# A change to a kernel

A Trainium2 kernel in raw Bass. Each change is traced through the code before it is run; then its result is given, and at the end why.

## The inputs

The reference program's inputs, by name, type and shape:

~~~text
x: float32 [2, 2048, 512]
cond_1024: float32 [2, 512]
L0_cond_Wx: float32 [512, 512]
L0_cond_Wh: float32 [512, 512]
L0_cond_b: float32 [512]
L0_ffn_w1: float32 [2048, 512]
L0_ffn_b1: float32 [2048]
L0_ffn_w2: float32 [512, 2048]
L0_ffn_b2: float32 [512]
~~~

## The kernel

This version passes the check below. Parts that the changes do not touch are left out, as marked.

~~~python
from contextlib import ExitStack
import concourse.bass as bass
from concourse import mybir
ALU = mybir.AluOpType
ACT = mybir.ActivationFunctionType
F32 = mybir.dt.float32
BF16 = mybir.dt.bfloat16
F16 = mybir.dt.float16
U16 = mybir.dt.uint16
I16 = mybir.dt.int16
I32 = mybir.dt.int32
AX_X = mybir.AxisListType.X
AX_XY = mybir.AxisListType.XY
AX_XYZ = mybir.AxisListType.XYZ
P = 128
BATCH, T, D, F = 2, 2048, 512, 2048
KT = D // P
FT = F // P
COLS = P
CHUNKS = COLS // BATCH
STEPS = T // CHUNKS
# ... lines 22 to 24 left out
assert FIXED % 4 == 0 and STEPS % 2 == 0
# ... lines 26 to 29 left out
GTOK = 512
NTOK = BATCH * T
GROUPS = NTOK // GTOK
SLOTS_PER_GROUP = GTOK // COLS
FIRST_GROUP = (STEPS - GUESS) // SLOTS_PER_GROUP
assert FIRST_GROUP * SLOTS_PER_GROUP == STEPS - GUESS == FIXED
X_ORDER = tuple((i + FIRST_GROUP) % GROUPS for i in range(GROUPS))
HALF = GTOK // 2
# ... lines 38 to 42 left out
    step = STEPS - GUESS + (n - GUESS_FROM) // 2
    return step if n >= GUESS_FROM and (n - GUESS_FROM) % 2 == 0 and step < STEPS else None
KEPT, SPILL = 4, 3
LAST = 4
HELD = (8, 9, 10, 11)
PLACE = {0: 0, 1: 1, 2: 2, 3: 3, 5: 0, 6: 1, 7: 2}
SPILLED = (5, 6, 7)
TURNS = (1, 5, 6, 7, 3, 0, 2, LAST)
TOKENS = (5, 3, 6, 4, 7, 0, 1, 2)
def tokens(g):
    return TOKENS[g]
STORED_AT = {1: 1, 5: 0, 6: 3, 7: 0, 3: 3, 0: 0, 2: 2}
Q_SLOT = {6: 5, 7: 4, 3: 0, 0: 1, 2: 2, LAST: 6}
AHEAD = 2
assert GROUPS == KEPT + SPILL + 1
QUARTERS = 4
PAIRS = FT // 2
# ... lines 60 to 69 stand in the diff
ROW_BANK, COUNT_BANK = 7, 7
BESIDE_FIX = {4: (0, 3), 5: (3, 6), 6: (6, 9), 7: (9, 12), 8: (12, 15), 9: (15, 18),
              10: (18, 20), 11: (20, 23), 12: (23, 26)}
def holder_of(i):
    before = [e for e in range(i) if FIRST_BANK[e] == FIRST_BANK[i]]
    return before[-1] if before else None
def first_tile(i):
    return (i + 2) % FT
ACC_RING = 4
LATE = HELD[0]
SCALED_PAIRS = (GROUPS - 1) * PAIRS + LATE // 2
EPS = 1e-8
ROUND = 1.5 * 2.0 ** 23
ACT_MAX = 255.0
W_MIN, W_MAX = -128.0, 127.0
LOWEST = -1.0e30
BITS_UNIT = 2.0 ** -24
HQ_RING = 8
OWN = (0, 4, 8, 12)
Y_RING = KT
# ... lines 90 to 95 left out
def rnn_ffn_program(nc, xT, h0T, wx, wh, bT, w1, b1T, w2, b2T, ident, yT):
    with ExitStack() as ctx:
# ... lines 98 to 101 left out
        arena_words = (STEPS * KT * COLS + (1 + STEPS) * D + FT * GTOK
                       + HQ_RING * GTOK // 2 + GTOK)
        arena = sb("arena", [P, arena_words], F32)
        def part(at, words, dtype=F32):
            area = arena[:, at:at + words]
            return area if dtype == F32 else area.bitcast(dtype)
        xw_words = STEPS * KT * COLS
        xw_area = part(0, xw_words)
        xw = xw_area.rearrange("p (s k c) -> p s k c", s=STEPS, k=KT)
        q_words = GROUPS * KT * GTOK // 2
        q_ints = part(0, q_words, U16).rearrange("p (g k t) -> p g k t", g=GROUPS, k=KT)
        q = part(0, q_words, F16).rearrange("p (g k t) -> p g k t", g=GROUPS, k=KT)
        states_flat = part(xw_words, (1 + STEPS) * D)
# ... lines 115 to 118 left out
        fixed_flat = part(work, fixed_words)
        fixed = fixed_flat.rearrange("p (s k c) -> p s k c", k=KT, c=COLS)
        wx_sb = part(work, 2048).rearrange("p (k n) -> p k n", k=KT)
        w_in = part(work + 2048, 4096).rearrange("p (a n) -> p a n", a=2)
        assert fixed_words == 2048 + 4096
        after_fixed = work + fixed_words
        wh_sb = part(after_fixed, 2048).rearrange("p (k n) -> p k n", k=KT)
        wh_high = part(after_fixed + 2048, 1024, F16).rearrange("p (k n) -> p k n", k=KT)
        guess = part(after_fixed + 3072, 512, F16).rearrange("p (a k c) -> p a k c", a=2, k=KT)
        error = guess
        idle_in = part(after_fixed + 3584, GTOK // 2, BF16)
        seam_diff = part(after_fixed + 3584, 512).rearrange("p (k c) -> p k c", k=KT)
        error_first = part(after_fixed + 3584, GTOK // 2, F16).rearrange("p (k c) -> p k c", k=KT)
        def error_of(t):
            return error_first if t == 0 else error[:, t % 2]
        keep_words = FT * GTOK
        keep_at = xw_words + D - keep_words
        assert keep_at + KEPT * keep_words == work + keep_words
        keep_flat = part(keep_at, KEPT * keep_words)
        keep = keep_flat.rearrange("p (g f t) -> p g f t", g=KEPT, f=FT)
        rings = work + keep_words
        hidden = part(rings, HQ_RING * GTOK // 2, U16).rearrange("p (r t) -> p r t", r=HQ_RING)
        hq = part(rings, HQ_RING * GTOK // 2, F16).rearrange("p (r t) -> p r t", r=HQ_RING)
        q_second_ints = part(rings, KT * GTOK // 2, U16).rearrange("p (k t) -> p k t", k=KT)
        q_second = part(rings, KT * GTOK // 2, F16).rearrange("p (k t) -> p k t", k=KT)
        first_at = xw_words + D
        assert first_at == keep_at + STORED_AT[TURNS[0]] * keep_words
        q_first_ints = part(first_at, KT * GTOK // 2, U16).rearrange("p (k t) -> p k t", k=KT)
        q_first = part(first_at, KT * GTOK // 2, F16).rearrange("p (k t) -> p k t", k=KT)
        u_own = part(rings + HQ_RING * GTOK // 2, GTOK, I16).rearrange(
            "p (r t) -> p r t", r=2)
        last_tiles = FT - len(HELD)
        last_keep = part(0, last_tiles * GTOK).rearrange("p (f t) -> p f t", f=last_tiles)
        xb_pair = [part(at, KT * GTOK).rearrange("p (k t) -> p k t", k=KT)
                   for at in (last_tiles * GTOK, 0)]
        def xb(n):
            return xb_pair[n % 2]
        quarter_words = keep_words // QUARTERS
# ... lines 157 to 176 stand in the diff
        w1_words = sb("w1_words", [P, KT * F // 2], F32)
        w1t = w1_words[:, :].bitcast(F16).rearrange("p (k f) -> p k f", k=KT)
        wx_sums = w1_words[:, 0:4 * 2 * HALF].rearrange("p (i k n) -> p i k n", i=4, k=2)
        w2t = sb("w2t", [P, FT, D], F16)
        w1_ints = w2t
        x_done = x_in[:, X_ORDER[2]:X_ORDER[2] + 2]
        assert X_ORDER[3] == X_ORDER[2] + 1
        w2_ints = x_done.bitcast(F16).rearrange("p g k t -> p (g k t)").rearrange(
            "p (i f) -> p i f", i=KT)
        w2_words = HALF_F * HALF // 2
        assert 4 * w2_words == KT * F // 2
        def w2_part(c, r):
            return w2t[:, c * HALF_F:(c + 1) * HALF_F, r * HALF:(r + 1) * HALF]
        def w2_sum(m):
            area = w1_words[:, m * w2_words:(m + 1) * w2_words].bitcast(F16)
            return area.rearrange("p (f n) -> p f n", f=HALF_F)
        def last_at(f):
# ... lines 194 to 196 left out
        spill = nc.dram_tensor("spill", (SPILL, P, keep_words), F32, kind="Internal").ap()
# ... lines 198 to 307 left out
        spilled = [sem(f"spilled{n}") for n in range(QUARTERS)]
        fetched = [sem(f"fetched{n}") for n in range(QUARTERS)]
# ... lines 310 to 316 left out
        relu_ready = sem("relu_ready")
        own_rounded = sem("own_rounded")
        own_ready = sem("own_ready")
        whole_made = sem("whole_made")
        whole_sums = sem("whole_sums")
        w2_sums = sem("w2_sums")
        quarter_made = sem("quarter_made")
        quarter_taken = sem("quarter_taken")
# ... lines 325 to 327 left out
        y_ready = sem("y_ready")
# ... lines 329 to 332 left out
        xT_v = xT.rearrange("(k p) (g t) -> g p k t", p=P, t=GTOK)
        yT_v = yT.rearrange("(k p) (g t) -> g k p t", p=P, t=GTOK)
        xTk_v = xT.rearrange("(k p) (g t) -> g k p t", p=P, t=GTOK)
# ... lines 336 to 346 left out
        def wx_part(c, r):
            return wx_sb[:, 2 * c:2 * c + 2, r * HALF:(r + 1) * HALF]
        def x_part(i, c, t):
            return x_in[:, X_ORDER[i], 2 * c:2 * c + 2, t * HALF:(t + 1) * HALF]
        def x_sum(i, n):
            if n == 3:
                return x_part(i, 0, 1)
            if i < GROUPS - 2:
                free = xw_area[:, X_ORDER[GROUPS - 2 + i % 2] * KT * GTOK:][:, 0:KT * GTOK]
            else:
                free = x_in[:, X_ORDER[i - (GROUPS - 2)]].rearrange("p k t -> p (k t)")
            at = (1, 2, 4).index(n) * 2 * HALF
            return free[:, at:at + 2 * HALF].rearrange("p (k t) -> p k t", k=2)
# ... lines 360 to 364 left out
        def _(sp):
# ... lines 366 to 370 left out
            def load_x(i, par, first=False):
                if not first:
                    sp.wait_ge(x_landed[par], (i - 2) * 8 if par == 0 else (i - 1) * 8)
                nc.sync.dma_start(x_in[:, X_ORDER[i]], xT_v[X_ORDER[i]]).then_inc(x_landed[par], 16)
            def load_w(g, par, piece):
                sp.wait_ge(w_in_free, g + 1)
# ... lines 377 to 394 left out
            sp.wait_ge(product[3], GROUPS - 1)
            sp.wait_ge(w_in_free, 2 + KT)
# ... lines 397 to 399 left out
            sp.wait_ge(w1_turned, 16 * FT)
            sp.wait_ge(w_in_free, 2 + 2 * KT)
            for i in range(KT):
                nc.sync.dma_start_transpose(w2t[:, :, i * P:(i + 1) * P],
                                            w2_ints[:, i, :]).then_inc(w2_turned, 16)
            piece = keep_words // QUARTERS
            per = PAIRS // QUARTERS
            for s, g in enumerate(SPILLED):
                for n in range(QUARTERS):
                    sp.wait_ge(acc_kept, ACC_RING + TURNS.index(g) * PAIRS + (n + 1) * per)
                    if s > 0:
                        sp.wait_ge(spilled[n], 16 * s)
                    at = STORED_AT[g] * keep_words + n * piece
                    nc.sync.dma_start(spill[s, :, n * piece:(n + 1) * piece],
                                      keep_flat[:, at:at + piece]).then_inc(spilled[n], 16)
            def fetch(k):
                s, n = k // QUARTERS, k % QUARTERS
                if k < 2:
                    sp.wait_ge(relu_ready, PAIRS - len(OWN))
                    sp.wait_ge(own_ready, len(OWN))
# ... lines 420 to 427 stand in the diff
                nc.sync.dma_start(part(places[k], quarter_words),
                                  spill[s, :, n * piece:(n + 1) * piece]).then_inc(fetched[n], 16)
            def store(n):
                for d in range(KT):
                    sp.wait_ge(y_ready, Y_RING + n * KT + d + 1)
                    nc.sync.dma_start(yT_v[tokens(ORDER[n]), d], xb(n)[:, d]).then_inc(y_stored[d], 16)
            def load_again(n):
                for d in range(KT):
                    if n > 1:
                        sp.wait_ge(y_stored[d], (n - 1) * 16)
                    nc.sync.dma_start(xb(n)[:, d], xTk_v[tokens(ORDER[n]), d]).then_inc(xb_landed[n % 2][d], 16)
            sp.wait_ge(acc_ready, GROUPS * PAIRS)
            load_again(0)
            sp.wait_ge(relu_ready, 1)
            sp.wait_ge(own_ready, 1)
            load_again(1)
# ... lines 444 to 453 left out
            for d in range(KT):
                sp.wait_ge(y_stored[d], 16 * GROUPS)
        @block.gpsimd
        def _(pool):
# ... lines 458 to 462 left out
            def x_sums(i):
# ... lines 464 to 466 left out
                elif i > 2:
# ... lines 468 to 470 left out
                done = 4 * (i - 1)
                nc.gpsimd.tensor_tensor(x_sum(i, 1), x_part(i, 0, 1), x_part(i, 0, 0),
                                        ALU.subtract).then_inc(x_sums_ready, 1)
                pool.wait_ge(x_sums_ready, done + 1)
# ... lines 475 to 478 left out
                pool.wait_ge(x_sums_ready, done + 3)
# ... lines 480 to 490 left out
        def _(pe):
            pe.sem_inc(acc_kept, ACC_RING)
            pe.sem_inc(hq_used, HQ_RING)
            pe.sem_inc(y_ready, Y_RING)
            pe.sem_inc(y_half, 1)
            def idle_products(n, at, weights, source):
                for _ in range(n):
                    nc.tensor.matmul(bank[:, at, :], weights, source, start=True, stop=True)
            pe.wait_ge(idle_set, 1)
            idle_products(IDLE_START, 7, idle_in[:, 0:P], idle_in)
            def half_product(n, at, weights, x_half, first=False):
                for k in range(2):
                    for j in range(2):
                        mm = nc.tensor.matmul(bank[:, at, j * HALF:(j + 1) * HALF],
                                              weights[:, k, j * P:(j + 1) * P], x_half[:, k, :],
# ... lines 506 to 512 left out
                    elif k == 0 and guess_of(n) is not None:
# ... lines 514 to 545 left out
            def main_pass(first):
                with pe.Fori(0, STEPS // 2) as half:
                    s = half * 2
# ... lines 549 to 665 left out
            def keep_going(n, at=IDLE_BANK):
                idle_products(n, at, w2t[:, 0, 0:P], w2t[:, 0, 0:GTOK])
# ... lines 668 to 674 left out
            def unchecked_product(n, made):
                i, k = n // KT, n % KT
                mm = first_product(first_tile(i), k, q_first, FIRST_BANK[i])
                if i % 2 == 1 and k == KT - 1:
                    mm.then_inc(made, 1)
# ... lines 680 to 708 left out
            def first_pair(states_in, pair, made, last=False):
# ... lines 710 to 714 left out
                mm.then_inc(made, 1)
            def first_products(turn, states_in, last=False):
                for pair in range(PAIRS):
                    pe.wait_ge(acc_kept, turn * PAIRS + pair + 1)
# ... lines 719 to 727 left out
            def repair(r):
                pe.wait_ge(acc_kept, ACC_RING + PAIRS)
# ... lines 730 to 736 left out
            def first_again():
# ... lines 738 to 745 left out
                pe.wait_ge(kept_again, PAIRS)
# ... lines 747 to 750 left out
            for pair in range(SECOND_UNCHECKED, PAIRS):
# ... lines 752 to 755 left out
                else:
                    pe.wait_ge(acc_kept, PAIRS + pair + 1)
# ... lines 758 to 766 left out
            all_kept = ACC_RING + GROUPS * PAIRS - len(HELD) // 2
# ... lines 768 to 775 left out
            nc.tensor.matmul(bank[:, HIDDEN_BANK, P:P + 1], ones[:, :], stat_row[:, 0:1], start=True,
                             stop=True).then_inc(hid_spread, 1)
            keep_going(IDLE_HIDDEN[2], SPARE_BANK)
            pe.wait_ge(acc_kept, all_kept)
            pe.wait_ge(scales1_ready, 1)
            def second_product(g, f, d):
                return nc.tensor.matmul(bank[:, 4 + d, :], w2t[:, f, d * P:(d + 1) * P],
                                        hq[:, f % HQ_RING, :], start=(f == 0), stop=(f == FT - 1))
            def wait_hidden(g, f):
                first = f - f % 2
                mine = sum(o < first for o in OWN)
                if first in OWN:
                    pe.wait_ge(own_ready, g * len(OWN) + mine + 1)
                else:
                    pe.wait_ge(relu_ready, g * (PAIRS - len(OWN)) + first // 2 - mine + 1)
            def opening_products(g):
                for f in range(2):
# ... lines 793 to 799 stand in the diff
                for f in range(2):
                    second_product(g, f, KT - 1).then_inc(hq_used, 1)
            def last_products(g):
                for d in range(KT):
                    for f in range(FT - TOGETHER, FT):
                        if d == 0:
                            wait_hidden(g, f)
                        mm = second_product(g, f, d)
                        if d == KT - 1:
                            mm.then_inc(hq_used, 1)
                    if d < KT - 1:
                        mm.then_inc(y_acc, 1)
            def second_products(g):
                opening_products(g)
                for f in range(2, FT - TOGETHER):
                    wait_hidden(g, f)
                    for d in range(KT):
                        mm = second_product(g, f, d)
                    mm.then_inc(hq_used, 1)
                last_products(g)
            def quarter_product(at, weights, hidden_quarter, first=False):
# ... lines 821 to 850 stand in the diff
                else:
                    second_products(PLAIN.index(n))
        @block.scalar
        def _(act):
            x0_v = xTk_v[X_ORDER[0]]
            for k in range(KT):
                nc.scalar.dma_start(x_in[:, X_ORDER[0], k, :], x0_v[k]).then_inc(x0_in[k], 16)
            act.wait_ge(small_in, 32)
            def keep_direct(j):
                act.wait_ge(xw_acc, j + 1)
                first = X_ORDER[0] * SLOTS_PER_GROUP
                nc.scalar.activation(xw[:, first:first + SLOTS_PER_GROUP, j, :],
                                     bank[:, j, :].rearrange("p (s c) -> p s c", c=COLS),
                                     ACT.Identity, bias=b_sb[:, j:j + 1]).then_inc(xw_kept, 1)
            def keep_half(i, r, t, kept):
                out = xw_part(i, r, t)
                for j in range(2):
                    nc.scalar.activation(
                        out[:, :, j, :], bank[:, chain_bank(i), j * HALF:(j + 1) * HALF].rearrange(
# ... lines 870 to 961 left out
            def early_steps(first):
                with act.Fori(0, FIXED // 2) as half:
                    s = half * 2
# ... lines 965 to 985 left out
            def keep_tile(out, f, at, cols=slice(0, GTOK)):
                return nc.scalar.activation(out[:, cols], bank[:, at, cols], ACT.Identity,
                                            bias=bq1[:, f:f + 1], scale=s1_bits[:, f:f + 1])
            def keep_first(i, cols=slice(0, GTOK)):
                f = first_tile(i)
                return keep_tile(keep[:, STORED_AT[TURNS[0]], f, :], f, FIRST_BANK[i], cols)
            early_steps(0)
            covered = X_ORDER[2] * SLOTS_PER_GROUP
            with act.Fori(FIXED // 2, covered // 2) as half:
                for par in range(2):
                    late_step(0, half * 2 + par, par)
            act.wait_ge(w2_turned, 16 * KT)
            with act.Fori(covered // 2, STEPS // 2 - 1) as half:
                for par in range(2):
                    late_step(0, half * 2 + par, par)
# ... lines 1001 to 1012 left out
            for t in range(1, FIXED + 1):
# ... lines 1014 to 1016 left out
                if t == 7:
                    act.wait_ge(sums_scale_ready, 1)
                    act.wait_ge(acc_ready, 1)
                    keep_first(0, slice(0, HALF))
                elif t == 8:
                    keep_first(0, slice(HALF, GTOK)).then_inc(first_kept, 1)
                elif t == 9:
                    keep_first(1, slice(0, HALF))
                elif t == 10:
                    keep_first(1, slice(HALF, GTOK)).then_inc(acc_kept, 1)
                elif t == 11:
# ... lines 1028 to 1030 left out
            first_pairs_kept(2, PAIRS)
            act.wait_ge(flag_ready, 1)
            def repair(r):
                early_steps(r * STEPS)
                with act.Fori(FIXED // 2, STEPS // 2) as half:
                    for par in range(2):
                        late_step(r * STEPS, half * 2 + par, par)
                act.wait_ge(flag_ready, r + 1)
                act.sem_inc(flag_seen, 1)
            def kept_once_more():
                act.wait_ge(scales_again, 1)
                for pair in range(PAIRS):
# ... lines 1043 to 1045 left out
                act.wait_ge(made_again, PAIRS + SECOND_UNCHECKED)
# ... lines 1047 to 1053 left out
            for turn, g in enumerate(TURNS[:-1]):
# ... lines 1055 to 1057 left out
                staged = [s for s, h in enumerate(SPILLED)
                          if STORED_AT[h] == at and TURNS.index(h) < turn]
# ... lines 1060 to 1063 left out
                for pair in range(PAIRS):
                    act.wait_ge(acc_ready, turn * PAIRS + pair + 1)
                    if turn >= 2:
                        act.wait_ge(kept_seen, (turn - 2) * PAIRS + pair + 1)
                    if staged and pair % (PAIRS // QUARTERS) == 0:
                        act.wait_ge(spilled[pair * QUARTERS // PAIRS], (staged[-1] + 1) * 16)
                    f = 2 * pair
                    keep_pair(keep[:, at, f:f + 2, :], f)
            for pair in range(PAIRS):
                f = 2 * pair
                if f not in HELD:
                    act.wait_ge(acc_ready, (GROUPS - 1) * PAIRS + pair + 1)
# ... lines 1076 to 1080 left out
            def hidden_source(g, f):
                if g == LAST:
                    return last_pair(f)
                return fetched_pair(g, f) if g in SPILLED else keep[:, g, f:f + 2, :]
            def ring_pair(i, f):
                g = ORDER[PLAIN[i]]
                if g in SPILLED:
                    act.wait_ge(fetched[f // QUARTERS], (SPILLED.index(g) + 1) * 16)
                act.wait_ge(hq_used, i * FT + f + 2)
                if g == LAST and f in HELD:
                    for e in range(2):
                        made = nc.scalar.activation(
                            hidden[:, (f + e) % HQ_RING, :], bank[:, (f + e) % 8, :], ACT.Relu,
                            bias=bias1[:, f + e:f + e + 1], scale=scale1[:, f + e:f + e + 1])
                else:
                    made = nc.scalar.activation(hidden[:, f % HQ_RING:f % HQ_RING + 2, :],
                                                hidden_source(g, f), ACT.Relu,
                                                scale=s_hid_inv[:, 0:1])
                made.then_inc(relu_ready, 1)
            def whole_pairs(i, first, end):
                g = ORDER[BY_QUARTERS[i]]
# ... lines 1102 to 1108 stand in the diff
                act.wait_ge(hq_used, HQ_RING + i * FT + FT)
                act.wait_ge(y_ready, Y_RING + PLAIN[i] * KT)
                nc.scalar.mul(y_scaled[:, :], bank[:, 4 + d, :],
                              s2_bits[:, d:d + 1]).then_inc(y_half, 1)
            ring_pair(0, 2)
            ring_pair(0, 6)
            whole_pairs(0, 0, 2)
            act.wait_ge(scales2_ready, 1)
            ring_pair(0, 10)
            whole_pairs(0, 2, 4)
            ring_pair(0, 14)
            whole_pairs(0, 4, 6)
            ring_pair(1, 2)
            scale_output(0)
            ring_pair(1, 6)
# ... lines 1124 to 1137 stand in the diff
                ins.then_inc(link, 1)
                dve.wait_ge(link, value)
            nc.vector.memset(idle_in, 0.0).then_inc(idle_set, 1)
            nc.vector.memset(seam_over[:, 3:4], 0.0)
            dve.sem_inc(w_in_free, 2)
            W_LINKS = 6
            def begin_integers(g, scales, inverses, absmax, first, n, halfway=None):
                par = g % 2
                dve.wait_ge(w_landed[par], g * 8 + (16 - 8 * par))
                src = w_in[:, par, :].rearrange("p (a d) -> p a d", a=n)
                cols = slice(first, first + n)
                linked(nc.vector.tensor_reduce(absmax[:, cols], src, AX_X, ALU.max,
                                               apply_absolute_value=True), w_link, g * W_LINKS + 1)
                linked(nc.vector.tensor_scalar(scales[:, cols], absmax[:, cols], EPS, 1.0 / W_MAX,
                                               ALU.max, ALU.mult), w_link, g * W_LINKS + 2)
                linked(nc.vector.reciprocal(inverses[:, cols], scales[:, cols]), w_link,
                       g * W_LINKS + 3)
# ... lines 1155 to 1256 left out
            def early_steps(first):
                with dve.Fori(0, FIXED // 2) as half:
                    s = half * 2
# ... lines 1260 to 1262 left out
            def late_steps(first, until):
                with dve.Fori(FIXED // 2, until // 2) as half:
                    s = half * 2
# ... lines 1266 to 1308 left out
            def state_scale(link, done):
                linked(nc.vector.tensor_scalar(s_in[:, :], bank[:, SCALE_BANK, 0:1], EPS,
                                               1.0 / ACT_MAX, ALU.max, ALU.mult), link, done + 1)
                linked(nc.vector.reciprocal(s_in_inv[:, :], s_in[:, :]), link, done + 2)
# ... lines 1313 to 1316 left out
            def check_seams(r):
                base = (r - 1) * SEAM_LINKS + 3
                done = (r + 1) * (STEPS * KT) + KT
# ... lines 1320 to 1329 left out
                dve.wait_ge(state_ready, done - 1)
                largest(0, KT - 1, 0)
                dve.wait_ge(state_ready, done)
# ... lines 1333 to 1338 left out
            def group_states(g):
                at = tokens(g) * (KT * GTOK)
                if tokens(g) < FIRST_GROUP:
                    group = fixed_flat[:, at:at + KT * GTOK]
                else:
                    group = states_flat[:, at + D:at + D + KT * GTOK]
# ... lines 1345 to 1375 left out
            def beside_step(t):
# ... lines 1377 to 1379 left out
                elif t == 2:
# ... lines 1381 to 1383 left out
                elif t == 3:
                    quantise_first(1, q_ready)
                    quantise_first(2, q_ready)
                elif t == 4:
                    quantise_first(3, q_ready)
                    scale_of_sums(chain)
                elif t == 5:
                    bits_of_sums(chain)
                    bias_steps(chain, b1_sb, s1_inv, t1)
                elif t == 6:
# ... lines 1394 to 1442 left out
            def scaled_again():
# ... lines 1444 to 1448 left out
                dve.wait_ge(acc_ready, PAIRS + SECOND_UNCHECKED)
                dve.wait_ge(acc_kept, ACC_RING + PAIRS)
# ... lines 1451 to 1461 left out
                dve.wait_ge(kept_again, PAIRS)
# ... lines 1463 to 1466 left out
            for turn, g in enumerate(TURNS):
                if turn + AHEAD < GROUPS:
                    quantise_ahead(turn + AHEAD)
                for pair in range(LATE // 2 if g == LAST else PAIRS):
                    f = first_tile(2 * pair) if turn == 0 else 2 * pair
                    dve.wait_ge(acc_kept, ACC_RING + turn * PAIRS + pair + 1)
                    source = last_pair(f) if g == LAST else keep[:, STORED_AT[g], f:f + 2, :]
# ... lines 1474 to 1476 left out
            for f, width in ((LATE, 2), (LATE + 2, 2), (LATE + 4, 2), (LATE + 6, 1), (LATE + 7, 1)):
                if f == FT - 2:
                    dve.wait_ge(half_ready, 1)
                else:
                    dve.wait_ge(acc_ready, (GROUPS - 1) * PAIRS + f // 2 + 1)
# ... lines 1482 to 1486 left out
            dve.wait_ge(acc_seen, PAIRS - HELD[0] // 2)
# ... lines 1488 to 1499 left out
            def output(i, tiles, last=False):
                n = PLAIN[i]
                for d in tiles:
                    dve.wait_ge(xb_ready, n * KT + d + 1)
                    if d == KT - 1 and not last:
                        dve.wait_ge(y_half, 1 + i + 1)
                        nc.vector.tensor_tensor(xb(n)[:, d], y_scaled[:, :], xb(n)[:, d],
                                                ALU.add).then_inc(y_ready, 1)
                        continue
                    if d < KT - 1:
                        dve.wait_ge(y_acc, i * (KT - 1) + d + 1)
                    else:
                        dve.wait_ge(hq_used, HQ_RING + i * FT + FT)
                    nc.vector.scalar_tensor_tensor(
                        out=xb(n)[:, d], in0=bank[:, 4 + d, :], scalar=s2_bits[:, d:d + 1],
                        in1=xb(n)[:, d], op0=ALU.mult, op1=ALU.add).then_inc(y_ready, 1)
            def ring_pair(i, f):
                g = ORDER[PLAIN[i]]
                if g in SPILLED:
                    dve.wait_ge(fetched[f // QUARTERS], (SPILLED.index(g) + 1) * 16)
                if g == LAST and f in HELD:
                    for e in range(2):
                        nc.vector.tensor_scalar(u_own[:, e, :], bank[:, (f + e) % 8, :],
                                                scale1[:, f + e:f + e + 1], bias1[:, f + e:f + e + 1],
                                                ALU.mult, ALU.add).then_inc(own_rounded, 1)
                    dve.wait_ge(own_rounded, 2)
                    dve.wait_ge(hq_used, i * FT + f + 2)
                    nc.vector.tensor_scalar(hidden[:, f % HQ_RING:f % HQ_RING + 2, :], u_own[:, :, :],
                                            0.0, ACT_MAX, ALU.max, ALU.min).then_inc(own_ready, 1)
                    return
                dve.wait_ge(hq_used, i * FT + f + 2)
                if g == LAST:
                    source = last_pair(f)
                else:
                    source = fetched_pair(g, f) if g in SPILLED else keep[:, g, f:f + 2, :]
                nc.vector.tensor_scalar(hidden[:, f % HQ_RING:f % HQ_RING + 2, :], source,
                                        s_hid_inv[:, :], 0.0, ALU.mult,
                                        ALU.max).then_inc(own_ready, 1)
            def w2_sum_made(m, a, b, op):
                if m in (1, 3):
                    dve.wait_ge(w2_sums, m)
# ... lines 1541 to 1557 stand in the diff
                if made > 1:
                    dve.wait_ge(quarter_taken, TAKEN * i + min(made - 1, TAKEN))
                for j in range(2):
                    d = 2 * r + j
                    dve.wait_ge(xb_ready, n * KT + d + 1)
                    block = xb(n)[:, d, t * HALF:(t + 1) * HALF]
                    added = nc.vector.scalar_tensor_tensor(
                        out=block, in0=bank[:, at, j * HALF:(j + 1) * HALF],
                        scalar=s2_bits[:, d:d + 1], in1=block, op0=ALU.mult, op1=ALU.add)
                    if done is y_ready:
                        added.then_inc(y_ready, 1)
                if done is quarter_taken:
                    added.then_inc(quarter_taken, 1)
            ring_pair(0, OWN[0])
            ring_pair(0, OWN[1])
            chain(nc.vector.tensor_scalar(s2[:, :], w2_scale[:, :], s_hid[:, :], None, ALU.mult))
            chain(nc.vector.reciprocal(s2_inv[:, :], s2[:, :]))
            chain(nc.vector.tensor_scalar(s2_bits[:, :], s2[:, :], 1.0 / BITS_UNIT, None, ALU.mult))
            bias_steps(chain, b2_sb, s2_inv, t2)
            quantised_bias(chain, bq2, b2_sb, s2, t2)
            chain(nc.vector.tensor_scalar(scale1[:, :], s1_bits[:, :], s_hid_inv[:, :], None, ALU.mult))
            chain(nc.vector.tensor_scalar(bias1[:, :], bq1[:, :], s_hid_inv[:, :], None, ALU.mult))
            dve.sem_inc(scales2_ready, 1)
            ring_pair(0, OWN[2])
            w2_sum_made(0, w2_part(0, 1), w2_part(1, 1), ALU.add)
            ring_pair(0, OWN[3])
            w2_sum_made(1, w2_sum(0), w2_part(0, 0), ALU.subtract)
            ring_pair(1, OWN[0])
            output(0, range(KT - 1))
            ring_pair(1, OWN[1])
            output(0, range(KT - 1, KT))
            ring_pair(1, OWN[2])
# ... lines 1590 to 1614 stand in the diff
    import concourse.bacc as bacc
    from concourse.bass_utils import run_bass_kernel_spmd
    def steps_first(a):
        a = np.asarray(a).reshape(BATCH, CHUNKS, STEPS, D)
        return np.ascontiguousarray(a.transpose(3, 2, 1, 0).reshape(D, NTOK))
    def by_partition(a, tiles):
        return np.ascontiguousarray(np.asarray(a).reshape(tiles, P).T)
    h0 = np.asarray(inputs["cond_1024"]).T.reshape(KT, P, BATCH).transpose(1, 0, 2)
    arrays = {
        "x_t": steps_first(inputs["x"]),
        "h0_t": np.ascontiguousarray(h0),
        "wx": np.ascontiguousarray(inputs["L0_cond_Wx"]),
        "wh": np.ascontiguousarray(inputs["L0_cond_Wh"]),
        "b_t": by_partition(inputs["L0_cond_b"], KT),
        "w1": np.ascontiguousarray(inputs["L0_ffn_w1"]),
        "b1_t": by_partition(inputs["L0_ffn_b1"], FT),
        "w2": np.ascontiguousarray(inputs["L0_ffn_w2"]),
# ... lines 1632 to 1642 left out
~~~

## The check

Each version is built for the chip and then run in the instruction-level simulator with its race detector on. The run must end, and the outputs must be finite and agree with the reference within bounds. A version can fail by a data race, a semaphore race, a deadlock, NaN or inf, wrong values, a read of memory that it has not written, or a refusal by the build. The simulator fills memory that was never written with NaN and refuses most reads of bytes that still belong to an earlier tile.

## Change 1, to the kernel above

~~~diff
--- before.py
+++ after.py
@@ -60,10 +60,13 @@
 LAST_TURN = GROUPS - 1
 SECOND_UNCHECKED = 2
 ORDER = (LAST, 3, 0, 5, 1, 6, 2, 7)
-BY_QUARTERS = (2, 4, 6)
-PLAIN = (0, 1, 3, 5, 7)
+BY_QUARTERS = (2, 4, 5, 6)
+PLAIN = (0, 1, 3, 7)
 HALF_F = FT // 2
-CHAIN_BANK, PLAIN_BANK, OTHER_BANK = 0, 1, 2
+QUARTER_BANKS = ((0, 1, 2), (0, 1, 2), (4, 5, 6), (0, 1, 2))
+STRIDED = 6
+BORROWED = 0
+assert ORDER[BY_QUARTERS[2]] == STRIDED and ORDER[BY_QUARTERS[0]] == BORROWED
 TAKEN = 5
 FIRST_BANK = (0, 1, 2, 3, 0, 1, 6, 4, 5, 2, 3, 0, 1, 6, 4, 5)
 SCALE_ROW_BANK, SCALE_BANK = 0, 1
@@ -157,20 +160,30 @@
         assert KT * GTOK == quarter_words and last_tiles * GTOK == 3 * quarter_words
         places = ([quarter_words, 2 * quarter_words]
                   + [keep_at + 3 * keep_words + n * quarter_words for n in range(QUARTERS)]
-                  + [keep_at + n * quarter_words for n in range(QUARTERS)]
+                  + [keep_at + n * quarter_words for n in range(2)]
+                  + [quarter_words, 2 * quarter_words]
                   + [keep_at + keep_words + n * quarter_words for n in range(2)])
         def fetched_pair(g, f):
             at = places[SPILLED.index(g) * QUARTERS + f // QUARTERS] + f % QUARTERS * GTOK
             return part(at, 2 * GTOK).rearrange("p (e t) -> p e t", e=2)
+        def strided_at(f):
+            return places[SPILLED.index(STRIDED) * QUARTERS + f // QUARTERS] + f % QUARTERS * GTOK
+        assert strided_at(QUARTERS) == strided_at(0) + quarter_words
+        assert strided_at(3 * QUARTERS) == strided_at(2 * QUARTERS) + quarter_words
         def whole_ints(g, pair):
-            return part(keep_at + g * keep_words + pair * GTOK, GTOK, U16).rearrange(
-                "p (e t) -> p e t", e=2)
+            at = strided_at(2 * pair) if g == STRIDED else keep_at + g * keep_words + pair * GTOK
+            return part(at, GTOK, U16).rearrange("p (e t) -> p e t", e=2)
         def whole_part(g, c, t):
+            if g == STRIDED:
+                half = part(strided_at(c * HALF_F), HALF_F * GTOK, F16)
+                half = half.rearrange("p (a z) -> p a z", a=HALF_F // 2)[:, :, 0:2 * GTOK]
+                return half.rearrange("p a (e t u) -> p a e t u", e=2, t=2)[:, :, :, t, :]
             half = part(keep_at + g * keep_words + c * HALF_F * GTOK // 2, HALF_F * GTOK // 2, F16)
-            return half.rearrange("p (f t u) -> p f t u", f=HALF_F, t=2)[:, :, t, :]
+            return half.rearrange("p (a e t u) -> p a e t u", e=2, t=2, u=HALF)[:, :, :, t, :]
         def whole_sum(g, m):
-            at = keep_at + g * keep_words + keep_words // 2 + (m - 1) * HALF_F * HALF // 2
-            return part(at, HALF_F * HALF // 2, F16).rearrange("p (f u) -> p f u", f=HALF_F)
+            home = BORROWED if g == STRIDED else g
+            at = keep_at + home * keep_words + keep_words // 2 + (m - 1) * HALF_F * HALF // 2
+            return part(at, HALF_F * HALF // 2, F16).rearrange("p (a e u) -> p a e u", e=2, u=HALF)
         y_scaled = part((last_tiles + KT) * GTOK, GTOK)
         assert (last_tiles + KT + 1) * GTOK <= keep_at
         assert Q_SLOT[LAST] * KT * GTOK // 2 >= last_tiles * GTOK
@@ -420,8 +433,13 @@
                 elif k < 2 + QUARTERS:
                     sp.wait_ge(relu_ready, 2 * (PAIRS - len(OWN)))
                     sp.wait_ge(own_ready, 2 * len(OWN))
+                elif k < 2 * QUARTERS:
+                    sp.wait_ge(quarter_made, 7)
+                elif k < 2 + 2 * QUARTERS:
+                    sp.wait_ge(relu_ready, 2 * (PAIRS - len(OWN)) + 2)
+                    sp.wait_ge(own_ready, 2 * len(OWN) + 2)
                 else:
-                    sp.wait_ge(quarter_made, 7 if k < 2 + 2 * QUARTERS else 14)
+                    sp.wait_ge(quarter_made, 14)
                 sp.wait_ge(spilled[n], 16 * SPILL)
                 if s > 0:
                     sp.wait_ge(fetched[n], 16 * s)
@@ -793,7 +811,9 @@
                     wait_hidden(g, f)
                     for d in range(KT - 1):
                         if f == 0:
-                            if g > 0:
+                            if g == len(PLAIN) - 1:
+                                pe.wait_ge(y_ready, Y_RING + (BY_QUARTERS[2] + 1) * KT)
+                            elif g > 0:
                                 pe.wait_ge(y_ready, Y_RING + PLAIN[g - 1] * KT + d + 1)
                         second_product(g, f, d)
                 pe.wait_ge(y_half, g + 1)
@@ -821,30 +841,36 @@
                 for f in range(HALF_F):
                     for j in range(2):
                         mm = nc.tensor.matmul(bank[:, at, j * HALF:(j + 1) * HALF],
-                                              weights[:, f, j * P:(j + 1) * P], hidden_quarter[:, f, :],
+                                              weights[:, f, j * P:(j + 1) * P],
+                                              hidden_quarter[:, f // 2, f % 2, :],
                                               start=(first and f == 0 and j == 0),
                                               stop=(f == HALF_F - 1), skip_group_check=True)
                 mm.then_inc(quarter_made, 1)
             def products_by_quarters(i):
                 g = ORDER[BY_QUARTERS[i]]
                 pe.wait_ge(whole_made, (i + 1) * PAIRS)
-                if i > 0:
-                    pe.wait_ge(y_ready, Y_RING + (BY_QUARTERS[i - 1] + 1) * KT)
-                quarter_product(CHAIN_BANK, w2_part(0, 0), whole_part(g, 0, 0), first=True)
-                quarter_product(PLAIN_BANK, w2_part(1, 0), whole_part(g, 1, 0), first=True)
+                chain_at, plain_at, other_at = QUARTER_BANKS[i]
+                if i == 1:
+                    pe.wait_ge(y_ready, Y_RING + (BY_QUARTERS[0] + 1) * KT)
+                elif i == 2:
+                    pe.wait_ge(y_ready, Y_RING + (PLAIN[2] + 1) * KT)
+                elif i == 3:
+                    pe.wait_ge(y_ready, Y_RING + (BY_QUARTERS[1] + 1) * KT)
+                quarter_product(chain_at, w2_part(0, 0), whole_part(g, 0, 0), first=True)
+                quarter_product(plain_at, w2_part(1, 0), whole_part(g, 1, 0), first=True)
                 pe.wait_ge(w2_sums, 2)
                 pe.wait_ge(whole_sums, 4 * i + 3)
                 pe.wait_ge(quarter_taken, TAKEN * i + 1)
-                quarter_product(CHAIN_BANK, w2_sum(1), whole_sum(g, 2))
-                quarter_product(OTHER_BANK, w2_sum(0), whole_sum(g, 1), first=True)
+                quarter_product(chain_at, w2_sum(1), whole_sum(g, 2))
+                quarter_product(other_at, w2_sum(0), whole_sum(g, 1), first=True)
                 pe.wait_ge(w2_sums, 4)
                 pe.wait_ge(quarter_taken, TAKEN * i + 3)
-                quarter_product(CHAIN_BANK, w2_sum(2), whole_sum(g, 3))
+                quarter_product(chain_at, w2_sum(2), whole_sum(g, 3))
                 pe.wait_ge(quarter_taken, TAKEN * i + 4)
-                quarter_product(OTHER_BANK, w2_sum(3), whole_part(g, 1, 1))
+                quarter_product(other_at, w2_sum(3), whole_part(g, 1, 1))
                 pe.wait_ge(whole_sums, 4 * i + 4)
                 pe.wait_ge(quarter_taken, TAKEN * i + 5)
-                quarter_product(CHAIN_BANK, w2_part(1, 1), whole_sum(g, 4))
+                quarter_product(chain_at, w2_part(1, 1), whole_sum(g, 4))
             for n in range(GROUPS):
                 if n in BY_QUARTERS:
                     products_by_quarters(BY_QUARTERS.index(n))
@@ -1102,7 +1128,9 @@
                 for pair in range(first, end):
                     if pair > 0:
                         act.wait_ge(whole_made, i * PAIRS + pair)
-                    nc.scalar.activation(whole_ints(g, pair), keep[:, g, 2 * pair:2 * pair + 2, :],
+                    if g in SPILLED:
+                        act.wait_ge(fetched[2 * pair // QUARTERS], (SPILLED.index(g) + 1) * 16)
+                    nc.scalar.activation(whole_ints(g, pair), hidden_source(g, 2 * pair),
                                          ACT.Relu, scale=s_hid_inv[:, 0:1]).then_inc(whole_made, 1)
             def scale_output(i):
                 d = KT - 1
@@ -1124,14 +1152,18 @@
             whole_pairs(0, 6, 8)
             ring_pair(1, 10)
             ring_pair(1, 14)
-            for i in range(len(BY_QUARTERS)):
-                ring_pair(i + 2, 2)
-                scale_output(i + 1)
-                ring_pair(i + 2, 6)
-                if i + 1 < len(BY_QUARTERS):
-                    whole_pairs(i + 1, 0, PAIRS)
-                ring_pair(i + 2, 10)
-                ring_pair(i + 2, 14)
+            ring_pair(2, 2)
+            scale_output(1)
+            ring_pair(2, 6)
+            whole_pairs(1, 0, PAIRS)
+            ring_pair(2, 10)
+            ring_pair(2, 14)
+            whole_pairs(2, 0, PAIRS // 2)
+            scale_output(2)
+            whole_pairs(2, PAIRS // 2, PAIRS)
+            whole_pairs(3, 0, PAIRS)
+            for f in (2, 6, 10, 14):
+                ring_pair(3, f)
         @block.vector
         def _(dve):
             def linked(ins, link, value):
@@ -1541,17 +1573,20 @@
                 nc.vector.tensor_tensor(w2_sum(m), a, b, op).then_inc(w2_sums, 1)
             def difference(g, m, a, b):
                 nc.vector.tensor_tensor(whole_sum(g, m), a, b, ALU.subtract).then_inc(whole_sums, 1)
-            def first_sums(i):
+            def hidden_sum(i, m):
                 g = ORDER[BY_QUARTERS[i]]
-                dve.wait_ge(whole_made, (i + 1) * PAIRS)
-                difference(g, 1, whole_part(g, 0, 1), whole_part(g, 0, 0))
-                difference(g, 3, whole_part(g, 1, 1), whole_part(g, 0, 1))
-            def second_sums(i):
-                g = ORDER[BY_QUARTERS[i]]
-                dve.wait_ge(whole_sums, 4 * i + 1)
-                difference(g, 2, whole_part(g, 1, 1), whole_sum(g, 1))
-                dve.wait_ge(whole_sums, 4 * i + 3)
-                difference(g, 4, whole_part(g, 1, 0), whole_sum(g, 2))
+                if m == 1:
+                    dve.wait_ge(whole_made, i * PAIRS + PAIRS // (2 if g == STRIDED else 1))
+                    difference(g, 1, whole_part(g, 0, 1), whole_part(g, 0, 0))
+                elif m == 3:
+                    dve.wait_ge(whole_made, (i + 1) * PAIRS)
+                    difference(g, 3, whole_part(g, 1, 1), whole_part(g, 0, 1))
+                elif m == 2:
+                    dve.wait_ge(whole_sums, 4 * i + 1)
+                    difference(g, 2, whole_part(g, 1, 1), whole_sum(g, 1))
+                else:
+                    dve.wait_ge(whole_sums, 4 * i + 3)
+                    difference(g, 4, whole_part(g, 1, 0), whole_sum(g, 2))
             def take(i, made, r, t, at, done):
                 n = BY_QUARTERS[i]
                 dve.wait_ge(quarter_made, 7 * i + made)
@@ -1590,25 +1625,54 @@
             w2_sum_made(2, w2_part(0, 0), w2_part(0, 1), ALU.subtract)
             w2_sum_made(3, w2_part(1, 0), w2_sum(1), ALU.subtract)
             ring_pair(1, OWN[3])
-            first_sums(0)
-            second_sums(0)
-            for i in range(len(BY_QUARTERS)):
-                output(i + 1, range(KT))
-                take(i, 1, 0, 0, CHAIN_BANK, quarter_taken)
-                take(i, 2, 0, 0, PLAIN_BANK, quarter_taken)
-                ring_pair(i + 2, OWN[0])
-                take(i, 3, 0, 1, CHAIN_BANK, quarter_taken)
-                take(i, 4, 1, 1, OTHER_BANK, quarter_taken)
-                ring_pair(i + 2, OWN[1])
-                take(i, 5, 1, 1, CHAIN_BANK, quarter_taken)
-                take(i, 6, 0, 1, OTHER_BANK, y_ready)
-                take(i, 7, 1, 0, CHAIN_BANK, y_ready)
-                ring_pair(i + 2, OWN[2])
-                if i + 1 < len(BY_QUARTERS):
-                    first_sums(i + 1)
-                ring_pair(i + 2, OWN[3])
-                if i + 1 < len(BY_QUARTERS):
-                    second_sums(i + 1)
+            for m in (1, 3, 2, 4):
+                hidden_sum(0, m)
+            def take_chain(i, made, r, t, done=quarter_taken):
+                take(i, made, r, t, QUARTER_BANKS[i][0], done)
+            def take_plain(i):
+                take(i, 2, 0, 0, QUARTER_BANKS[i][1], quarter_taken)
+            def take_other(i, made, r, t, done=quarter_taken):
+                take(i, made, r, t, QUARTER_BANKS[i][2], done)
+            output(1, range(KT))
+            take_chain(0, 1, 0, 0)
+            take_plain(0)
+            ring_pair(2, OWN[0])
+            take_chain(0, 3, 0, 1)
+            take_other(0, 4, 1, 1)
+            ring_pair(2, OWN[1])
+            take_chain(0, 5, 1, 1)
+            take_other(0, 6, 0, 1, y_ready)
+            take_chain(0, 7, 1, 0, y_ready)
+            ring_pair(2, OWN[2])
+            hidden_sum(1, 1)
+            hidden_sum(1, 3)
+            ring_pair(2, OWN[3])
+            hidden_sum(1, 2)
+            hidden_sum(1, 4)
+            output(2, range(KT))
+            for i in (1, 2):
+                take_chain(i, 1, 0, 0)
+                take_plain(i)
+                hidden_sum(i + 1, 1)
+                take_chain(i, 3, 0, 1)
+                take_other(i, 4, 1, 1)
+                hidden_sum(i + 1, 3)
+                take_chain(i, 5, 1, 1)
+                hidden_sum(i + 1, 2)
+                take_other(i, 6, 0, 1, y_ready)
+                take_chain(i, 7, 1, 0, y_ready)
+                hidden_sum(i + 1, 4)
+            take_chain(3, 1, 0, 0)
+            take_plain(3)
+            ring_pair(3, OWN[0])
+            take_chain(3, 3, 0, 1)
+            take_other(3, 4, 1, 1)
+            ring_pair(3, OWN[1])
+            take_chain(3, 5, 1, 1)
+            take_other(3, 6, 0, 1, y_ready)
+            take_chain(3, 7, 1, 0, y_ready)
+            ring_pair(3, OWN[2])
+            ring_pair(3, OWN[3])
             output(len(PLAIN) - 1, range(KT), last=True)
 def kernel(**inputs):
     import numpy as np
~~~

### Trace

1. Hunks in order.
 - Constants: `BY_QUARTERS = (2, 4, 5, 6)`, `PLAIN = (0, 1, 3, 7)`; `QUARTER_BANKS`, `STRIDED = 6`, `BORROWED = 0`.
 - Layout: `places[8:10]` move to `quarter_words, 2 * quarter_words`; `whole_ints` and `whole_part` gain a strided form, `whole_part` and `whole_sum` a pair axis, and `whole_sum` the `BORROWED` home for group 6.
 - `fetch`: new waits for k = 6..9.
 - `opening_products`: a new `y_ready` wait for the last plain group.
 - `products_by_quarters`: banks per i, new `y_ready` waits, indexing `f // 2, f % 2`.
 - ACT: `whole_pairs` reads `hidden_source` and waits `fetched`; its schedule is unrolled.
 - DVE: `hidden_sum` replaces the two sum functions; its schedule is unrolled.

2. Constants. `ORDER = (4, 3, 0, 5, 1, 6, 2, 7)`, so quarter groups are 0, 1, 6, 2 and plain groups 4, 3, 5, 7. `ORDER[BY_QUARTERS[2]]` is 6 and `ORDER[BY_QUARTERS[0]]` is 0, so that assertion holds. Every n from 0 to 7 appears once.

3. Layout. With qw = 2048 words and kw = 8192:
 - group 5 (k = 0..3): qw, 2qw, keep_at+3kw, +qw;
 - group 6 (k = 4..7): keep_at+3kw+2qw, +3qw, keep_at, keep_at+qw;
 - group 7 (k = 8..11): qw, 2qw, keep_at+kw, +qw.

 `strided_at(4)` is `places[5]` = `places[4]` + qw, and `strided_at(12)` is `places[7]` = `places[6]` + qw. Both assertions hold, and each half c of group 6 is 4096 contiguous words.

4. Shapes. Strided `whole_part`: 8192 F16 values as a=4, z=2048, cut to 1024, then split e=2, t=2, u=256; selecting t leaves [P, 4, 2, 256]. The plain form has 4096 values, also a=4. `whole_sum` has 2048 values, a=4, e=2, u=256. All agree. Is the strided form legal for `tensor_tensor`? Steps 2048, 512, 1 do not merge, so it needs three free dimensions. The Trainium skill page on DVE scalar operands gives that layout three 3-D patterns, and the SBUF page takes partitions from dim 0 separately, so it fits. The matmul operand `hidden_quarter[:, f // 2, f % 2, :]` is 256 contiguous values.

5. In-place conversion. For group 6, `whole_ints` writes 512 words at the start of the pair's own 1024-word source. Does a write overtake a read? Output element j lands at byte 2j and its input is at byte 4j, so writes trail reads. No other pair's source is touched. The `fetched[2 * pair // QUARTERS]` wait at 32 precedes each pair: pairs 0,1 use index 0 and pairs 6,7 index 3.

6. Borrowed sums. They lie at keep_at+4096 to keep_at+8192; group 6's third and fourth quarters lie at keep_at to keep_at+4096, so they are disjoint. Could DVE overwrite group 0's sums while PE reads them? The first write, `hidden_sum(2, 1)`, follows `take_plain(1)`, which waits `quarter_made` at 9. All seven products of i=0 were counted by 7.

7. `fetch`.
 - k = 6, 7 overwrite group 0's ints. `quarter_made` at 7 includes the last product, which waited `whole_sums` at 4; both PE and DVE readers are finished.
 - k = 8, 9 overwrite group 5's first two quarters, read by f = 0, 4 on DVE and f = 2, 6 on ACT. The waits are `relu_ready` 4·2+2 = 10 and `own_ready` 10; each engine adds four per plain group, so 9 and 10 are exactly those pairs. The `fetched[n]` wait at 32 orders the older DMA.
 - k = 10, 11 overwrite group 1's ints after `quarter_made` 14, which covers i=1.

 The xb blocks occupy 0..qw and 3qw..4qw, clear of qw..3qw.

8. PE banks. i=1 (n=4) waits `y_ready` 4+3·4 = 16: group n=2 has left banks 0–2. i=2 waits 4+(3+1)·4 = 20: every tile of `output(2)` has been read from banks 4–6. ACT's bank 7 read is on a bank i=2 never writes. i=3 waits 4+(4+1)·4 = 24: n=4 has left banks 0–2. Plain 3 waits 4+(5+1)·4 = 28: n=5 has left banks 4–6. Its bank 7 waits `y_half` at 4, which is the initial 1 plus `scale_output` 0, 1, 2. No bank is overwritten early.

9. `y_ready` order on DVE: `output(1)` n=1, take 0 n=2, `output(2)` n=3, takes 1, 2, 3 for n=4, 5, 6, then n=7. Four increments each, in n order. The thresholds in step 8 therefore mean what they are used for.

10. Sums. `hidden_sum` runs 1, 3, 2, 4, so m=2 waits 4i+1 (sum 1) and m=4 waits 4i+3 (sum 2). `hidden_sum(2, 1)` waits `whole_made` 16+4 = 20 and reads only c=0, which is pairs 0..3. m=3 reads c=1 and waits 24. For i=3, m=1 waits 32, needed because its sums cover the source's second half. PE's 4i+3 and 4i+4 keep their meaning.

11. A cycle around n=4? DVE needs `whole_made` 24 for `hidden_sum(2, 3)` before `take_chain(1, 5)`. ACT reaches 24 after `scale_output(2)`, which needs `hq_used` 8+32+16 = 56 (PE finished n=3) and `y_ready` 16 (take 0). Both precede `output(2)`. `output(2)`'s last tile needs `y_half` 4, behind only `whole_pairs(2, 0, 4)` and fetches 4, 5. So compute engines have no cycle, given fetches 6 and 7.

12. Besides the `spilled[n]` and `fetched[n]` waits, fetches 6, 7 need only `quarter_made` 7. They are now needed before `take_chain(1, 5)`, where f=8 of group 6 was formerly read only after take 7 of n=4. The SP lines that order `fetch`, `store` and `load_again` (444 to 453) are left out. A `store(4)` placed ahead of fetch 6 would close a cycle; no printed line shows that. Fetches 8, 9: take 5 of i=0 follows `ring_pair(2, OWN[1])`, so `quarter_made` 7 already implies that DVE issue. ACT's f=6 pair needs `hq_used` 40, `y_ready` 8 and group 5's second quarter. Nothing later than their former wait is added except that pair.

13. The end. DVE `ring_pair(3, 0)` and `(3, 4)` need `hq_used` 50 and 54; after n=3 it stands at 56, so they pass before PE reaches n=7. f=8 needs 58 and comes after take 7 of i=3, when PE can run n=7. Group 7's pairs wait `fetched` at 48. `output(3)` waits `y_acc` 10 to 12 and `hq_used` 72, matching four plain groups.

14. `y_scaled`: `scale_output(2)` waits `y_ready` 4+12 = 16, beyond `output(1)`'s read at 12. A stale copy cannot be read: `output(2)` waits `y_half` 4.

15. Weighing. No printed line gives a fault. The riskiest new access is group 6's sums in group 0's space, closed by `dve.wait_ge(quarter_made, 7 * i + made)` in `take_plain(1)`. The remaining risk is a deadlock from SP's unseen order (step 12). The forecast is a pass.

Verdict before the run: it passes the check (chance of passing: 83 in 100).

### Result

The version passed the check. It also gave the right result on a Trainium2 chip.

## Why change 1 passed

A near version failed with a data race:

~~~text
RaceCondition: Single-core race (core 0)
WRITE(arena) without proper synchronization with prior op READ(arena) which is Activation instruction #441, but this WRITE is only synchronized with Activation instructions through #440.
Prior Instruction I-4423 : ACT Activation wait:S[whole_made]>=12 out=[dt.uint16@arena_set+37888:[[88064, 128], [1, 1024]]] in=[dt.float32@arena_set+20992:[[44032, 128], [1, 1024]], 0, dt.float32@s_hid_inv_set:[[1, 128], [1, 1]], 0] func=ActivationFunctionType.Relu  update:S[whole_made]++1
[cut]
~~~

From that version to this one:

~~~diff
--- before.py
+++ after.py
@@ -1577,5 +1577,5 @@
                 g = ORDER[BY_QUARTERS[i]]
                 if m == 1:
-                    dve.wait_ge(whole_made, i * PAIRS + PAIRS // 2)
+                    dve.wait_ge(whole_made, i * PAIRS + PAIRS // (2 if g == STRIDED else 1))
                     difference(g, 1, whole_part(g, 0, 1), whole_part(g, 0, 0))
                 elif m == 3:
~~~

The version passes. The delicate point is where `whole_sum` puts its results. For groups 0, 1 and 2 it writes the second half of the group's own float source: sum 1 takes 1024 words from `keep_words // 2`, exactly the input of pair 4.

Group 6 differs: its sums go to `BORROWED`, so `hidden_sum(2, 1)` needs only the four pairs it reads. The line that keeps both cases right is `PAIRS // (2 if g == STRIDED else 1)`.

The near version waited `i * PAIRS + PAIRS // 2` for every group. For `i == 1` that is 12. The message names an ACT read waiting `S[whole_made]>=12`, which is pair 4 of group 1, with input at arena word 20992 for 1024 words. Its own increment makes the count 13, so a DVE wait for 12 leaves that read unordered. `whole_sum(1, 1)` starts at the same word, so it is likely the racing write. This version waits for 16 there.

The rule, that a write must wait for the earlier read's completion, comes from the message; the overlap comes from the code.

The other early access, sums in group 0's space, is kept safe by `take_plain(1)`, which waits `quarter_made` at 9 after all seven products of `i == 0`.

The trace in hindsight. Step 10 decided it, with step 6. It gave `hidden_sum(2, 1)` the count 20 and noted for i=3 "needed because its sums cover the source's second half"; the same reason applies to i=1 at 16, which it did not spell out and where the near version raced. The last step ranked the borrowed space above this wait.

Recounted, one line is false: step 1 lists new `fetch` waits for k = 6..9, but k = 6 and 7 waited `quarter_made` at 7 before as well, so only k = 8 and 9 get a new wait. The verdict does not rest on it.

Step 12 rested on left-out SP lines; the pass settles that their order does not deadlock. It likewise settles the operand form in step 4 for the build, and the chip run gave the right result.

To carry over. When a wait is shortened because one group's results go to borrowed space, check each remaining group whose results overwrite its own source: there the wait must cover the reads of the overwritten bytes, not only the bytes the instruction reads.
